# A change to a kernel

A Trainium2 kernel in raw Bass. Each change is traced through the code before it is run; then its result is given, and at the end why.

## The inputs

From the reference program:

~~~python
kernel_name = 'mk_vit_tower_postln_d1_tok_img256_r4_fcc871'
~~~

The reference program's inputs, by name, type and shape:

~~~text
x: float32 [8, 64, 128, 64]
L0_tok_W: float32 [64, 1152]
L0_attn_Q: float32 [8, 64, 64]
L0_attn_E: float32 [8, 64, 64]
L0_ffn_Wr: float32 [64, 8]
L0_ffn_br: float32 [8]
L0_ffn_W1: float32 [8, 64, 64]
L0_ffn_b1: float32 [8, 64]
L0_ffn_g1: float32 [8, 64]
L0_ffn_be1: float32 [8, 64]
L0_ffn_m1: float32 [8, 64]
L0_ffn_v1: float32 [8, 64]
L0_ffn_W2: float32 [8, 64, 64]
L0_ffn_b2: float32 [8, 64]
L0_ffn_g2: float32 [8, 64]
L0_ffn_be2: float32 [8, 64]
L0_ffn_m2: float32 [8, 64]
L0_ffn_v2: float32 [8, 64]
L0_ffn_Wo: float32 [8, 64, 64]
L0_ffn_bo: float32 [8, 64]
~~~

## The kernel

This version passes the check below. Parts that the changes do not touch are left out, as marked.

~~~python
from contextlib import ExitStack
import concourse.bass as bass
from concourse import mybir
B, C, T, V = 8, 64, 128, 64
PATCH, STRIDE = 16, 8
NPATCH = T // STRIDE
FREQ = PATCH // 2 + 1
GF = 2 * FREQ
D = 64
NTOK = V * NPATCH
CH = 128
NC = NTOK // CH
HEADS = 8
HP = HEADS // 2
EXP = 8
EP = EXP // 2
# ... lines 17 to 19 left out
QS = 4
NPAR = 10
LN_EPS = 1e-5
BN_EPS = 1e-3
def build(nc, x, tok_w, att_q, att_e, wr, br, w1, b1, g1, be1, m1, v1, w2, b2, g2, be2, m2, v2, wo, bo,
          dft, ident_in, mask_in, sel_in, fold_in, out):
    f32, f32r = mybir.dt.float32, mybir.dt.float32r
    ALU, ACT, AX = mybir.AluOpType, mybir.ActivationFunctionType, mybir.AxisListType
    ctx = ExitStack()
    with ctx:
        def sb(name, shape, dt=f32, into=ctx):
            return into.enter_context(nc.sbuf_tensor(name, shape, dt))
        def sem(name):
            return ctx.enter_context(nc.semaphore(name))
        ident = sb("ident", [128, 128])
# ... lines 35 to 46 left out
        par_rows = sb("par_rows", [NPAR * EP, 128])
        par = sb("par", [128, NPAR, EP])
        bn_scale = sb("bn_scale", [128, 2, EP])
        bn_bias = sb("bn_bias", [128, 2, EP])
        bn_tmp = sb("bn_tmp", [128, 2, EP])
        eps_ln = sb("eps_ln", [128, 1])
        eps_bn = sb("eps_bn", [128, 1])
# ... lines 54 to 61 left out
        with ExitStack() as early:
            xring = sb("xring", [128, 4, NPATCH, QS * V], into=early)
        x1t_hi = sb("x1t_hi", [128, NC, B, CH], f32r)
        x1t_lo = sb("x1t_lo", [128, NC, B, CH], f32r)
        with ExitStack() as att:
            h_t = sb("h_t", [128, B // 2, NTOK], into=att)
            q_stack = sb("q_stack", [128, HEADS * D], f32r, into=att)
            e_t = sb("e_t", [128, HP, D], into=att)
            s_f = sb("s_f", [128, GB, CH], into=att)
            s_hi = sb("s_hi", [128, 2, GB, CH], f32r, into=att)
            s_lo = sb("s_lo", [128, 2, GB, CH], f32r, into=att)
            s_tok = sb("s_tok", [128, 2, GB, 2, D], into=att)
            with ExitStack() as prep:
                a_w = sb("a_w", [128, 2, QS, D], into=prep)
                a_pad = sb("a_pad", [128, D], into=prep)
                dft_sb = sb("dft_sb", [GF, 2, 2 * QS], into=prep)
                x_edge = sb("x_edge", [128, B, V], into=prep)
                wg = sb("wg", [GF, D, C], into=prep)
                w2_diag = sb("w2_diag", [128, EP, 128], into=prep)
                nat = sb("nat", [128, HEADS * D], into=prep)
                nat2 = sb("nat2", [128, HEADS * D], into=prep)
                split_hi = sb("split_hi", [128, HEADS * D], f32r, into=prep)
                e_nat = sb("e_nat", [D, HP, 2 * D], into=prep)
            q_hi = sb("q_hi", [128, 2, HP, GB, CH], f32r, into=att)
            q_lo = sb("q_lo", [128, 2, HP, GB, CH], f32r, into=att)
            o_sb = sb("o_sb", [128, 2, 2, HP, CH], into=att)
            w_t = sb("w_t", [128, HP, GB, CH], into=att)
            r_t = sb("r_t", [128, GB, CH], into=att)
            g_sum = sb("g_sum", [128, B, D], into=att)
            g_hi = sb("g_hi", [128, B, 128], f32r, into=att)
            g_lo = sb("g_lo", [128, B, 128], f32r, into=att)
        with ExitStack() as ffn:
            sel_sb = sb("sel_sb", [EXP, EP * 128], into=ffn)
            w_bc = sb("w_bc", [128, EP, NTOK], into=ffn)
# ... lines 96 to 100 left out
            wbo = sb("wbo", [128, NC, D], into=ffn)
            h2r = sb("h2r", [128, 2, GT], into=ffn)
            h1 = sb("h1", [128, 2, GT], into=ffn)
            h1_hi = sb("h1_hi", [128, 2, EP, GT], f32r, into=ffn)
            h1_lo = sb("h1_lo", [128, 2, EP, GT], f32r, into=ffn)
            y_t = sb("y_t", [128, GT], into=ffn)
# ... lines 107 to 113 stand in the diff
        par_loaded, w2_loaded, small_loaded = sem("par_loaded"), sem("w2_loaded"), sem("small_loaded")
        stored = [sem(f"stored{i}") for i in range(2)]
        w2_zeroed, fills, g_zeroed = sem("w2_zeroed"), sem("fills"), sem("g_zeroed")
        a_mm, a_ready, e_t_mm, e_t_ready, par_mm, par_ready = (sem("a_mm"), sem("a_ready"), sem("e_t_mm"),
                                                             sem("e_t_ready"), sem("par_mm"), sem("par_ready"))
        qs_hi_done, qs_top_done, qs_ready = sem("qs_hi_done"), sem("qs_top_done"), sem("qs_ready")
        ws_hi_done, ws_ready, bn_step, bn_sqrt, bn_ready = (sem("ws_hi_done"), sem("ws_ready"), sem("bn_step"),
                                                            sem("bn_sqrt"), sem("bn_ready"))
        tok_mm, ht_act, ht_dve = sem("tok_mm"), sem("ht_act"), sem("ht_dve")
        w2_split = sem("w2_split")
        r_mm, r_done, fold_mm, y_mm, yt_done, yfold_mm = [
            sem(n) for n in ("r_mm", "r_done", "fold_mm", "y_mm", "yt_done", "yfold_mm")]
        rs_done = sem("rs_done")
        h1h_done, h1l_done = sem("h1h_done"), sem("h1l_done")
        sf_done, sh_done, sl_done = sem("sf_done"), sem("sh_done"), sem("sl_done")
        q_mm, qh_done, ql_done = sem("q_mm"), sem("qh_done"), sem("ql_done")
        st_mm, st_done = sem("st_mm"), sem("st_done")
        score_mm, o_done, w_mm, wt_done = sem("score_mm"), sem("o_done"), sem("w_mm"), sem("wt_done")
        g_mm, gsum_done, gh_done, gl_done = sem("g_mm"), sem("gsum_done"), sem("gh_done"), sem("gl_done")
        ln_y, ln_sum, ln_mean, ln_xm, ln_sq, ln_var, ln_std, ln_rstd = [
            sem(n) for n in ("ln_y", "ln_sum", "ln_mean", "ln_xm", "ln_sq", "ln_var", "ln_std", "ln_rstd")]
        xs_done, x1_done, feat_done = sem("xs_done"), sem("x1_done"), sem("feat_done")
        xt_mm, xth_done, xtl_done = sem("xt_mm"), sem("xth_done"), sem("xtl_done")
        sqrt_table, sel_loaded = sem("sqrt_table"), sem("sel_loaded")
        feat_part, ft_mm, ft_done, lg_mm, soft, gate_exp = (sem("feat_part"), sem("ft_mm"), sem("ft_done"),
                                                           sem("lg_mm"), sem("soft"), sem("gate_exp"))
        gt_mm, gt_done, wb_mm, wb_done, wbo_mm, wbo_done, x1b_done = (
            sem("gt_mm"), sem("gt_done"), sem("wb_mm"), sem("wb_done"), sem("wbo_mm"), sem("wbo_done"),
            sem("x1b_done"))
        z1_mm, h1_done, z2_mm, h2r_done, h2w_done = (sem("z1_mm"), sem("h1_done"), sem("z2_mm"), sem("h2r_done"),
                                                     sem("h2w_done"))
        o_y, o_sum, o_mean, o_xm, o_sq, o_var, o_std, o_rstd, o_ready = [
            sem(n) for n in ("o_y", "o_sum", "o_mean", "o_xm", "o_sq", "o_var", "o_std", "o_rstd", "o_ready")]
# ... lines 147 to 152 left out
        def bank3(i, a):
            return bank[i][:, :].rearrange("p (a b) -> p a b", a=a)
        slots = [xring[:, s, :, :].rearrange("p m (s v) -> p m s v", s=QS) for s in range(4)]
# ... lines 156 to 158 left out
        TOK_TURN, Q_TURN, G_TURN, X_TURN, TURNS = 0, 1, 5, 6, 7
        def turn_bank(bh, turn):
            return (4, 7)[(bh * TURNS + turn) % 2]
        block = ctx.enter_context(nc.Block())
        @block.sync
        def _(sp):
# ... lines 165 to 182 stand in the diff
            def store(m, c, bh):
                sp.wait_ge(o_ready, m + 1)
                sp.dma_start(group(out_v, bh, c), o_ln[:, bh, :, :]).then_inc(stored[bh], 16)
            with sp.Fori(0, NC) as c:
                for bh in range(2):
                    store(2 * c + bh, c, bh)
            for bh in range(2):
                sp.wait_ge(stored[bh], 16 * NC)
        @block.gpsimd
        def _(pool):
            nc.gpsimd.memset(w2_diag[:, :, :], 0.0).then_inc(w2_zeroed, 1)
            nc.gpsimd.memset(eps_ln[:, :], LN_EPS).then_inc(fills, 1)
            nc.gpsimd.memset(eps_bn[:, :], BN_EPS).then_inc(fills, 1)
# ... lines 196 to 199 left out
            nc.gpsimd.memset(par[:, 0, :], 0.0).then_inc(xtl_done, 1)
            def s_low(m, bh, own):
# ... lines 202 to 204 left out
                nc.gpsimd.tensor_tensor(s_lo[:, bh, :, :], s_f[:, :, :], s_hi[:, bh, :, :],
                                        ALU.subtract).then_inc(sl_done, 1)
            def g_low(m, bh, own):
                bs = slice(GB * bh, GB * bh + GB)
                pool.wait_ge(gh_done, 2 * m + 2)
                pool.wait_ge(*own)
                for half in range(2):
# ... lines 212 to 214 left out
                    nc.gpsimd.tensor_tensor(g_lo[blk, bs, blk], g_sum[blk, bs, :], g_hi[blk, bs, blk],
                                            ALU.subtract).then_inc(gl_done, 1)
# ... lines 217 to 272 left out
        def _(act):
            act.dma_start(ident[:, :], ident_in).then_inc(const_loaded, 16)
            act.dma_start(mask[:, :], mask_in).then_inc(const_loaded, 16)
            act.dma_start(fold[:, :], fold_in).then_inc(const_loaded, 16)
            for h2 in range(2):
                src = att_e[HP * h2:HP * h2 + HP].rearrange("hp i j -> i hp j")
                act.dma_start(e_nat[:, :, D * h2:D * h2 + D], src).then_inc(e_loaded, 16)
            nat_v = nat[:, :].rearrange("p (hp h2 j) -> p hp h2 j", hp=HP, h2=2)
            for half in range(2):
                rows = slice(64 * half, 64 * half + 64)
                for h2 in range(2):
                    act.dma_start(nat_v[rows, :, h2, :],
                                  att_q[HP * h2:HP * h2 + HP].rearrange("hp i j -> i hp j")).then_inc(q_loaded, 16)
                act.dma_start(nat2[rows, :].rearrange("p (e h) -> p e h", e=EXP),
                              w1.rearrange("e d h -> d e h")).then_inc(w1_loaded, 16)
            for n, p in enumerate((b1, g1, be1, m1, v1, b2, g2, be2, m2, v2)):
                act.dma_start(par_rows[EP * n:EP * n + EP, :],
                              p.rearrange("(ep e2) h -> ep (e2 h)", e2=2)).then_inc(par_loaded, 16)
            act.wait_ge(w2_zeroed, 1)
            w2_v = w2.rearrange("(ep e2) h k -> e2 h ep k", e2=2)
            for e2 in range(2):
                blk = slice(64 * e2, 64 * e2 + 64)
                act.dma_start(w2_diag[blk, :, blk], w2_v[e2]).then_inc(w2_loaded, 16)
# ... lines 296 to 299 left out
            act.wait_ge(q_loaded, 64)
            nc.scalar.activation(split_hi[:, :], nat[:, :], ACT.Copy).then_inc(qs_hi_done, 1)
            nc.scalar.activation(q_stack[0:64, :], nat[0:64, :], ACT.Copy).then_inc(qs_top_done, 1)
            act.wait_ge(w1_loaded, 32)
            act.wait_ge(qs_ready, 1)
            nc.scalar.activation(split_hi[:, :], nat2[:, :], ACT.Copy).then_inc(ws_hi_done, 1)
# ... lines 306 to 321 stand in the diff
                    act.wait_ge(score_mm, 8 * m - 8)
                nc.scalar.activation(s_hi[:, bh, :, :], s_f[:, :, :], ACT.Copy).then_inc(sh_done, 1)
            def q_high(m, bh, hp, free):
                act.wait_ge(q_mm, 4 * m + hp + 1)
                if free and hp == 0:
                    act.wait_ge(w_mm, 4 * m - 4)
                nc.scalar.activation(q_hi[:, bh, hp, :, :], bank3(turn_bank(1 - bh, Q_TURN + hp), GB),
                                     ACT.Copy).then_inc(qh_done, 1)
            def s_tokens(m, bh, free):
# ... lines 331 to 334 left out
                tok = bank[turn_bank(1 - bh, TOK_TURN)][:, 0:GB * D].rearrange("p (a b) -> p a b", a=GB)
                nc.scalar.activation(s_tok[:, bh, :, :, :], tok.unsqueeze(2).broadcast_to((128, GB, 2, D)),
                                     ACT.Copy).then_inc(st_done, 1)
            def w_copy(m, k, bh, u, free):
# ... lines 339 to 341 left out
                nc.scalar.activation(w_t[:, :, u, :], bank3(w_bank, HP), ACT.Copy).then_inc(wt_done, 1)
            def r_copy(m):
                act.wait_ge(r_mm, m + 1)
                nc.scalar.activation(r_t[:, :, :], bank3(r_bank, GB), ACT.Copy).then_inc(r_done, 1)
            def keep_x1(m, c, bh):
                act.wait_ge(xs_done, m + 1)
                nc.scalar.activation(group(x1, bh, c), xs[:, :, 0, :], ACT.Copy).then_inc(x1_done, 1)
            def g_high(m, bh):
# ... lines 350 to 352 left out
                for half in range(2):
                    blk = slice(64 * half, 64 * half + 64)
                    nc.scalar.activation(g_hi[blk, bs, blk], g_sum[blk, bs, :], ACT.Copy).then_inc(gh_done, 1)
            def x_high(m, c, bh, at):
                act.wait_ge(xt_mm, m + 1)
                nc.scalar.activation(group(x1t_hi, bh, c), bank3(at, GB), ACT.Copy).then_inc(xth_done, 1)
# ... lines 359 to 361 left out
            def ln_sqrt(m, s_var, s_std):
                act.wait_ge(s_var, m + 1)
                nc.scalar.activation(std_ln[:, :], var_ln[:, :], ACT.Sqrt, bias=eps_ln[:, :],
                                     scale=1.0 / D).then_inc(s_std, 1)
            def step(c, bh, kind):
# ... lines 367 to 370 left out
                for u in range(GB):
# ... lines 372 to 378 left out
                    if ahead and u < 3:
                        q_high(m + 1, 1 - bh, (0, 1, 3)[u], prev)
# ... lines 381 to 383 left out
                    if ahead and u == 1:
                        q_high(m + 1, 1 - bh, 2, prev)
                    if prev and u == 1 and ahead:
                        g_high(m - 1, 1 - bh)
                    if kind != "last" and u == 2:
                        s_high(m + 2, bh, True)
                    if late and u == 2:
# ... lines 391 to 401 stand in the diff
            with act.Fori(1, NC - 1) as c:
                for bh in range(2):
                    step(c, bh, "mid")
            for bh in range(2):
                step(NC - 1, bh, "last")
            def hidden1(m, ep, free):
# ... lines 408 to 410 left out
                nc.scalar.activation(h1[:, ep % 2, :], bank[z1_bank[ep % 2]][:, :], ACT.Relu,
                                     bias=bn_bias[:, 0, ep:ep + 1], scale=bn_scale[:, 0, ep:ep + 1]).then_inc(h1_done, 1)
            def features(i, a, b):
                act.wait_ge(ft_mm, b)
                at = CH * (a - i * NC // 2)
                nc.scalar.activation(feat_t[:, CH * a:CH * b], bank[feat_bank[i]][0:D, at:at + CH * (b - a)], ACT.Copy,
                                     scale=1.0 / B).then_inc(ft_done, 1)
            r_copy(NG - 1)
            ln_sqrt(NG - 2, ln_var, ln_std)
            act.wait_ge(bn_ready, 2)
# ... lines 421 to 436 left out
            nc.scalar.activation(std_ln[:, :], red[:, 2, 0:GB], ACT.Sqrt).then_inc(sqrt_table, 1)
            for i in range(2):
                act.wait_ge(gt_mm, 4 * i + 4)
                nc.scalar.activation(gate_t[:, GT * i:GT * i + GT], bank[feat_bank[i]][0:EXP, :], ACT.Copy).then_inc(gt_done, 1)
# ... lines 441 to 446 left out
            def hidden2(m, ep, free):
# ... lines 448 to 450 left out
                nc.scalar.activation(h2r[:, ep % 2, :], bank[z2_bank[ep % 2]][:, :], ACT.Relu,
                                     bias=bn_bias[:, 1, ep:ep + 1], scale=bn_scale[:, 1, ep:ep + 1]).then_inc(h2r_done, 1)
            def y_copy(m):
                act.wait_ge(y_mm, m + 1)
                nc.scalar.activation(y_t[:, :], bank[yt_bank][:, :], ACT.Copy).then_inc(yt_done, 1)
            def expert_step(c, bh, kind):
                m = 2 * c + bh
                prev = not (kind == "first" and bh == 0)
                for ep in range(EP):
# ... lines 460 to 464 left out
                    if not prev:
                        if ep == 0:
                            act.wait_ge(wbo_mm, NC)
                            nc.scalar.activation(wbo[:, :, :], bank3(y_bank, NC), ACT.Copy).then_inc(wbo_done, 1)
                        gate_rows(EP + ep)
# ... lines 470 to 479 left out
                expert_step(NC - 1, bh, "last")
            ln_square(NG - 2, o_xm, o_sq)
            ln_sqrt(NG - 2, o_var, o_std)
            y_copy(NG - 1)
            ln_square(NG - 1, o_xm, o_sq)
# ... lines 485 to 500 stand in the diff
            dve.wait_ge(w1_loaded, 32)
            dve.wait_ge(ws_hi_done, 1)
            nc.vector.tensor_tensor(w1_stack[64:128, :], nat2[64:128, :], split_hi[64:128, :], ALU.subtract).then_inc(ws_ready, 1)
# ... lines 504 to 528 stand in the diff
                    dve.wait_ge(sl_done, m)
                for j in range(2):
                    src = h_t[64 * j:64 * j + 64, 2 * bh:2 * bh + 2, bass.ds(c * CH, CH)]
                    for half in range(2):
                        dst = s_f[64 * half:64 * half + 64, :, :].rearrange("p (a j) t -> p j a t", j=2)
                        last = nc.vector.tensor_copy(dst[:, j], src)
                last.then_inc(sf_done, 1)
            def q_low(m, bh, hp):
                dve.wait_ge(qh_done, 4 * m + hp + 1)
                nc.vector.tensor_tensor(q_lo[:, bh, hp, :, :], bank3(turn_bank(1 - bh, Q_TURN + hp), GB),
                                        q_hi[:, bh, hp, :, :], ALU.subtract).then_inc(ql_done, 1)
            def mask_scores(k, par_k, free):
                if free:
                    dve.wait_ge(w_mm, k - 1)
                for h2 in range(2):
                    dve.wait_ge(score_mm, 2 * k + h2 + 1)
                    nc.vector.tensor_tensor(o_sb[:, par_k, h2, :, :], bank3(score_bank[2 * par_k + h2], HP),
                                            mask[:, :].unsqueeze(1).broadcast_to((128, HP, CH)),
                                            ALU.mult).then_inc(o_done, 1)
            def ln_first(m, s, y, free):
                nc.vector.tensor_reduce(sum_ln[:, :], y, AX.X, ALU.add).then_inc(s["sum"], 1)
                dve.wait_ge(s["sum"], m + 1)
                nc.vector.tensor_scalar(mean_ln[:, :], sum_ln[:, :], 1.0 / D, None, ALU.mult).then_inc(s["mean"], 1)
# ... lines 552 to 554 left out
                nc.vector.tensor_tensor(xm_ln[:, :, :], y, per_token(mean_ln[:, :]),
                                        ALU.subtract).then_inc(s["xm"], 1)
            def ln_var_sum(m, s):
                dve.wait_ge(s["sq"], m + 1)
                nc.vector.tensor_reduce(var_ln[:, :], y_ln[:, :, :], AX.X, ALU.add).then_inc(s["var"], 1)
            def ln_reciprocal(m, s):
                dve.wait_ge(s["std"], m + 1)
                nc.vector.reciprocal(rstd_ln[:, :], std_ln[:, :]).then_inc(s["rstd"], 1)
            ln1 = dict(sum=ln_sum, mean=ln_mean, xm=ln_xm, sq=ln_sq, var=ln_var, std=ln_std, rstd=ln_rstd)
            ln2 = dict(sum=o_sum, mean=o_mean, xm=o_xm, sq=o_sq, var=o_var, std=o_std, rstd=o_rstd)
            def add_tokens(m, c, bh):
                dve.wait_ge(r_done, m + 1)
                for j in range(2):
                    at = r_t[64 * j:64 * j + 64, :, :].rearrange("p (a j) t -> p j a t", j=2)[:, j]
# ... lines 569 to 574 left out
            def g_add(m, bh, free):
# ... lines 576 to 579 left out
                nc.vector.tensor_tensor(g_sum[:, bs, :], g_sum[:, bs, :],
                                        bank[turn_bank(bh, G_TURN)][:, 0:GB * D].rearrange("p (a b) -> p a b", a=GB),
                                        ALU.add).then_inc(gsum_done, 1)
            def feature_sum(m, c, bh):
                dve.wait_ge(xs_done, m + 1)
                rows = xs[:, :, 0, :].rearrange("p b d -> p d b")
                at = feat[:, bass.ds(c, 1), :].rearrange("p a d -> p (a d)")
                if bh == 0:
                    nc.vector.tensor_reduce(at, rows, AX.X, ALU.add).then_inc(feat_done, 1)
                else:
                    nc.vector.tensor_reduce(feat_half[:, :], rows, AX.X, ALU.add).then_inc(feat_part, 1)
                    dve.wait_ge(feat_part, c + 1)
                    nc.vector.tensor_tensor(at, at, feat_half[:, :], ALU.add).then_inc(feat_done, 1)
            def x_low(m, c, bh, at):
                dve.wait_ge(xth_done, m + 1)
                nc.vector.tensor_tensor(group(x1t_lo, bh, c), bank3(at, GB), group(x1t_hi, bh, c),
                                        ALU.subtract).then_inc(xtl_done, 1)
            def step(c, bh, kind):
# ... lines 598 to 601 left out
                for u in range(GB):
                    k = 4 * m + u
                    if ahead or u < GB - 1:
                        mask_scores(k + 1, (u + 1) % 2, prev or u >= 1)
# ... lines 606 to 609 left out
                    if kind != "last" and u == 1:
                        s_stage(m + 2, c + 1, bh, True)
                    if ahead and u < 3:
                        q_low(m + 1, 1 - bh, (0, 1, 3)[u])
                    if ahead and u == 1:
                        q_low(m + 1, 1 - bh, 2)
                    if prev and u == 2:
                        center(m - 1, late)
                    if kind != "last" and u == 3:
                        g_add(m, bh, kind != "first" or bh == 1)
                    if prev and u == 3:
                        ln_var_sum(m - 1, ln1)
# ... lines 622 to 635 stand in the diff
                for bh in range(2):
                    step(c, bh, "mid")
            for bh in range(2):
                step(NC - 1, bh, "last")
            def hidden1_high(m, bh, ep, free):
                dve.wait_ge(h1_done, 4 * m + ep + 1)
# ... lines 642 to 659 left out
            ps_lg = bank[logit_bank][:, 0:NC * EXP].rearrange("p (c e) -> p c e", e=EXP)
            nc.vector.tensor_tensor(logit[:, :, :], ps_lg, br_sb[:, :].unsqueeze(1).broadcast_to((128, NC, EXP)),
                                    ALU.add).then_inc(soft, 1)
            dve.wait_ge(soft, 1)
            nc.vector.tensor_reduce(red[:, 0, :], logit[:, :, :], AX.X, ALU.max).then_inc(soft, 1)
            dve.wait_ge(soft, 2)
            nc.vector.tensor_tensor(logit[:, :, :], logit[:, :, :],
                                    red[:, 0, :].unsqueeze(2).broadcast_to((128, NC, EXP)), ALU.subtract).then_inc(soft, 1)
            dve.wait_ge(gate_exp, 1)
            nc.vector.tensor_reduce(red[:, 1, :], gate[:, :, :], AX.X, ALU.add).then_inc(soft, 1)
            dve.wait_ge(soft, 4)
            nc.vector.reciprocal(red[:, 2, :], red[:, 1, :]).then_inc(soft, 1)
            dve.wait_ge(soft, 5)
            nc.vector.tensor_tensor(gate[:, :, :], gate[:, :, :],
                                    red[:, 2, :].unsqueeze(2).broadcast_to((128, NC, EXP)), ALU.mult).then_inc(soft, 1)
# ... lines 675 to 692 left out
            def out_scale(m, c, bh, free):
# ... lines 694 to 697 left out
                nc.vector.tensor_tensor(o_ln[:, bh, :, :], xm_ln[:, :, :], per_token(rstd_ln[:, :]),
                                        ALU.mult).then_inc(o_ready, 1)
# ... lines 700 to 714 left out
            dve.wait_ge(wb_done, EP)
            for bh in range(2):
                expert_step(0, bh, "first")
            dve.wait_ge(wb_done, 2 * EP)
# ... lines 719 to 728 left out
                ln_var_sum(m, ln2)
                out_scale(m, NC - 1, m % 2, True)
        @block.tensor
        def _(pe):
            def mm(o, lhs_t, rhs, start=True, stop=True):
                return nc.tensor.matmul(o, lhs_t, rhs, start=start, stop=stop, skip_group_check=True)
# ... lines 735 to 778 stand in the diff
                mm(o, q_stack[:, cols], s_hi[:, bh, :, :], stop=False)
                mm(o, q_stack[:, cols], s_lo[:, bh, :, :], start=False).then_inc(q_mm, 1)
            def transposes(bh):
                for u in range(GB):
                    last = nc.tensor.transpose(bank[turn_bank(1 - bh, TOK_TURN)][:, D * u:D * u + D], s_f[0:D, u, :],
                                               ident[0:D, 0:D])
                last.then_inc(st_mm, 1)
            def scores(k, bh, u, free):
                for h2 in range(2):
                    rows = slice(64 * h2, 64 * h2 + 64)
                    if free:
                        pe.wait_ge(o_done, 2 * k - 3 + h2)
                    o = bank[score_bank[2 * (u % 2) + h2]][:, :]
                    mm(o, s_hi[rows, bh, u, :], q_hi[rows, bh, :, u, :], stop=False)
                    mm(o, s_hi[rows, bh, u, :], q_lo[rows, bh, :, u, :], start=False, stop=False)
                    mm(o, s_lo[rows, bh, u, :], q_hi[rows, bh, :, u, :], start=False).then_inc(score_mm, 1)
            def values(m, k, bh, u, kind):
# ... lines 796 to 798 left out
                if inter:
# ... lines 800 to 802 left out
                    mm(bank[w_bank][:, :], g_hi[:, b, :], q_hi[:, bh, :, u, :], stop=False)
                    mm(bank[w_bank][:, :], g_hi[:, b, :], q_lo[:, bh, :, u, :], start=False, stop=False)
                    mm(bank[w_bank][:, :], g_lo[:, b, :], q_hi[:, bh, :, u, :], start=False, stop=False)
                if u == 0:
                    pe.wait_ge(st_done, m + 1)
# ... lines 808 to 817 left out
            def outputs(m, bh, free):
# ... lines 819 to 821 left out
                for hp in range(HP):
                    half = hp % 2
# ... lines 824 to 839 left out
            def step(c, bh, kind):
# ... lines 841 to 844 left out
                for u in range(GB):
                    k = 4 * m + u
                    if ahead or u < GB - 1:
                        if u == GB - 1:
                            pe.wait_ge(ql_done, 4 * m + 8)
                        scores(k + 1, bh if u < GB - 1 else 1 - bh, (u + 1) % GB, prev or u >= 1)
                    if ahead and u == 0:
                        pe.wait_ge(sf_done, m + 2)
# ... lines 853 to 856 left out
                    if ahead and u == 0:
                        transposes(1 - bh)
                        pe.wait_ge(sl_done, m + 2)
                        if late:
                            pe.wait_ge(xtl_done, m - 1)
                        queries(m + 1, 1 - bh, 0)
                    if ahead and u == 1:
                        pe.wait_ge(st_done, m + 2)
                        queries(m + 1, 1 - bh, 1)
                    if ahead and u == 2:
                        pe.wait_ge(ql_done, 4 * m + 6)
                        queries(m + 1, 1 - bh, 3)
                    values(m, k, bh, u, kind)
                    if ahead and u == 1:
                        pe.wait_ge(ql_done, 4 * m + 5)
                        queries(m + 1, 1 - bh, 2)
                    if prev and u == 1:
                        fold_r(m - 1)
                    if kind != "last" and u == 2:
                        pe.wait_ge(ql_done, 4 * m + 7)
# ... lines 877 to 897 stand in the diff
                for bh in range(2):
                    step(c, bh, "mid")
            for bh in range(2):
                step(NC - 1, bh, "last")
            def layer1(m, c, bh, ep, free):
                if free or ep >= 2:
                    pe.wait_ge(h1_done, 4 * m + ep - 1)
                o = bank[z1_bank[ep % 2]][:, :]
                cols = slice(128 * ep, 128 * ep + 128)
                mm(o, w1_stack[:, cols], group(x1t_hi, bh, c), stop=False)
                mm(o, w1_stack[:, cols], group(x1t_lo, bh, c), start=False).then_inc(z1_mm, 1)
            def features(a, b):
                pe.wait_ge(feat_done, 2 * b)
                for c in range(a, b):
                    at = CH * (c % (NC // 2))
                    nc.tensor.transpose(bank[feat_bank[2 * c // NC]][0:D, at:at + CH], feat[:, c, :],
                                        ident[:, :]).then_inc(ft_mm, 1)
            def logits(a, b, done):
                pe.wait_ge(ft_done, done)
                for c in range(a, b):
                    mm(bank[logit_bank][:, EXP * c:EXP * c + EXP], feat_t[:, CH * c:CH * c + CH],
# ... lines 919 to 926 left out
            pe.wait_ge(xtl_done, NG - 2)
# ... lines 928 to 934 left out
            pe.wait_ge(xtl_done, NG - 1)
# ... lines 936 to 939 left out
            for c in range(NC):
                at = CH * (c % (NC // 2))
# ... lines 942 to 945 left out
            def gate_rows(i):
                if i >= 2:
                    pe.wait_ge(wb_done, i - 1)
                ep, half = i % EP, i // EP
# ... lines 950 to 961 left out
            def layer3(m, bh, free):
# ... lines 963 to 965 left out
                for ep in range(EP):
                    half = ep % 2
# ... lines 968 to 1007 left out
def _constants():
# ... lines 1009 to 1012 left out
    ident = np.eye(128)
# ... lines 1014 to 1031 left out
~~~

## The check

Each version is built for the chip and then run in the instruction-level simulator with its race detector on. The run must end, and the outputs must be finite and agree with the reference within bounds. A version can fail by a data race, a semaphore race, a deadlock, NaN or inf, wrong values, a read of memory that it has not written, or a refusal by the build. The simulator fills memory that was never written with NaN and refuses most reads of bytes that still belong to an earlier tile.

## Change 1, to the kernel above

~~~diff
--- before.py
+++ after.py
@@ -107,7 +107,7 @@
             h2w = sb("h2w", [128, 2, EP, GT], into=ffn)
             o_ln = sb("o_ln", [128, 2, GB, D], into=ffn)
         bank = [ctx.enter_context(nc.psum_tensor(f"bank{i}", [128, 512], f32)) for i in range(8)]
-        x_loaded = [sem(f"x_loaded{i}") for i in range(4)]
+        x_loaded = [[sem(f"x_loaded{i}_{part}") for part in range(2)] for i in range(4)]
         edge_loaded, wg_loaded, dft_loaded = sem("edge_loaded"), sem("wg_loaded"), sem("dft_loaded")
         const_loaded, q_loaded, e_loaded, w1_loaded = (sem("const_loaded"), sem("q_loaded"), sem("e_loaded"),
                                                        sem("w1_loaded"))
@@ -165,18 +165,20 @@
             with nc.allow_non_contiguous_dma(reason="64-channel rows of the tokenizer weight"):
                 sp.dma_start(wg[:, :, :], tok_w.rearrange("o (g c) -> g o c", c=C)).then_inc(wg_loaded, 16)
             sp.dma_start(dft_sb[:, :, :], dft).then_inc(dft_loaded, 16)
-            def load_x(b):
-                if b >= 4:
-                    sp.wait_ge(tok_mm, 4 * ((b - 4) // 2 + 1))
-                src = x[b].rearrange("c (m h s) v -> h c m (s v)", h=2, s=QS)
-                for half in range(2):
-                    sp.dma_start(xring[64 * half:64 * half + 64, b % 4, :, :], src[half]).then_inc(x_loaded[b % 4], 16)
-            load_x(0)
-            for half in range(2):
-                sp.dma_start(x_edge[64 * half:64 * half + 64, :, :],
-                             x[:, :, T - 1, :].rearrange("b c v -> c b v")).then_inc(edge_loaded, 16)
-            for b in range(1, B):
-                load_x(b)
+            parts = (slice(0, NPATCH // 2 + 1), slice(NPATCH // 2 + 1, NPATCH))
+            for p in range(B // 2):
+                if p >= 2:
+                    sp.wait_ge(tok_mm, 4 * (p - 1))
+                for part, blocks in enumerate(parts):
+                    for b in (2 * p, 2 * p + 1):
+                        src = x[b].rearrange("c (m h s) v -> h c m (s v)", h=2, s=QS)
+                        for half in range(2):
+                            sp.dma_start(xring[64 * half:64 * half + 64, b % 4, blocks, :],
+                                         src[half][:, blocks, :]).then_inc(x_loaded[b % 4][part], 16)
+                    if p == 0 and part == 0:
+                        for half in range(2):
+                            sp.dma_start(x_edge[64 * half:64 * half + 64, :, :],
+                                         x[:, :, T - 1, :].rearrange("b c v -> c b v")).then_inc(edge_loaded, 16)
             sp.wait_ge(rs_done, NG)
             sp.dma_start(sel_sb[:, :], sel_in).then_inc(sel_loaded, 16)
             out_v = out.rearrange("b (c p) d -> p c b d", p=CH)
@@ -306,16 +308,6 @@
             nc.scalar.activation(w1_stack[0:64, :], nat2[0:64, :], ACT.Copy).then_inc(ws_hi_done, 1)
             act.wait_ge(w2_loaded, 32)
             nc.scalar.activation(w2_hi[:, :, :], w2_diag[:, :, :], ACT.Copy).then_inc(w2_split, 1)
-            act.wait_ge(par_ready, 1)
-            act.wait_ge(fills, 2)
-            for n in range(2):
-                nc.scalar.activation(bn_tmp[:, n, :], par[:, 5 * n + 4, :], ACT.Sqrt, bias=eps_bn[:, :]).then_inc(bn_sqrt, 1)
-            hv = h_t[:, :, :].rearrange("p b (v n) -> p b n v", n=NPATCH)
-            for p in range(B // 2):
-                for g in range(2):
-                    act.wait_ge(tok_mm, 4 * p + 2 * g + 2)
-                    nc.scalar.activation(hv[0:64, p, 8 * g:8 * g + 8, :], bank3(2 * (p % 2) + g, 8)[0:64],
-                                         ACT.Copy).then_inc(ht_act, 1)
             def s_high(m, bh, free):
                 act.wait_ge(sf_done, m + 1)
                 if free:
@@ -391,11 +383,29 @@
                         keep_x1(m - 2, c - 1, bh)
                     if late and u == 3:
                         x_high(m - 2, c - 1, bh, turn_bank(bh, X_TURN))
+            hv = h_t[:, :, :].rearrange("p b (v n) -> p b n v", n=NPATCH)
+            def tokens(p, g):
+                act.wait_ge(tok_mm, 4 * p + 2 * g + 2)
+                nc.scalar.activation(hv[0:64, p, 8 * g:8 * g + 8, :], bank3(2 * (p % 2) + g, 8)[0:64],
+                                     ACT.Copy).then_inc(ht_act, 1)
+            for p in range(2):
+                for g in range(2):
+                    tokens(p, g)
             act.wait_ge(g_zeroed, 3)
             s_high(0, 0, False)
+            act.wait_ge(par_ready, 1)
+            act.wait_ge(fills, 2)
+            for n in range(2):
+                nc.scalar.activation(bn_tmp[:, n, :], par[:, 5 * n + 4, :], ACT.Sqrt, bias=eps_bn[:, :]).then_inc(bn_sqrt, 1)
+            tokens(2, 0)
             s_tokens(0, 0, False)
-            for hp in range(HP):
-                q_high(0, 0, hp, False)
+            q_high(0, 0, 0, False)
+            q_high(0, 0, 1, False)
+            tokens(2, 1)
+            q_high(0, 0, 2, False)
+            q_high(0, 0, 3, False)
+            tokens(3, 0)
+            tokens(3, 1)
             s_high(1, 1, False)
             for bh in range(2):
                 step(0, bh, "first")
@@ -485,16 +495,15 @@
             ln_sqrt(NG - 1, o_var, o_std)
         @block.vector
         def _(dve):
-            dve.wait_ge(a_mm, 2)
-            psa = bank[4][:, :].rearrange("p (o k) -> p k o", k=2 * QS)
-            nc.vector.tensor_copy(a_w[:, :, :, :].rearrange("p q s o -> p (q s) o"), psa).then_inc(a_ready, 1)
-            nc.vector.tensor_reduce(a_pad[:, :], bank[4][:, :].rearrange("p (o k) -> p o k", k=2 * QS)[:, :, QS:2 * QS],
-                                    AX.X, ALU.add).then_inc(a_ready, 1)
-            dve.wait_ge(e_t_mm, 1)
-            nc.vector.tensor_copy(e_t[:, :, :], bank[6][:, 0:HP * D].rearrange("p (a b) -> p a b", a=HP)).then_inc(e_t_ready, 1)
-            dve.wait_ge(par_mm, 1)
-            dve.wait_ge(xtl_done, 1)
-            nc.vector.tensor_copy(par[:, :, :].rearrange("p n e -> p (n e)"), bank[5][:, 0:NPAR * EP]).then_inc(par_ready, 1)
+            dve.wait_ge(a_mm, 1)
+            for i in range(2):
+                src = bank[4 + i][0:64, :].rearrange("p (o h k) -> p h k o", h=2, k=2 * QS)
+                for half in range(2):
+                    at = a_w[64 * half:64 * half + 64, :, :, D // 2 * i:D // 2 * i + D // 2]
+                    nc.vector.tensor_copy(at.rearrange("p q s o -> p (q s) o"), src[:, half]).then_inc(a_ready, 1)
+            dve.wait_ge(a_ready, 4)
+            nc.vector.tensor_reduce(a_pad[:, :], a_w[:, 1, :, :].rearrange("p s o -> p o s"), AX.X,
+                                    ALU.add).then_inc(a_ready, 1)
             dve.wait_ge(q_loaded, 64)
             dve.wait_ge(qs_hi_done, 1)
             nc.vector.tensor_tensor(q_stack[64:128, :], nat[64:128, :], split_hi[64:128, :], ALU.subtract).then_inc(qs_ready, 1)
@@ -504,25 +513,6 @@
             dve.wait_ge(w2_split, 1)
             dve.wait_ge(w2_loaded, 32)
             nc.vector.tensor_tensor(w2_lo[:, :, :], w2_diag[:, :, :], w2_hi[:, :, :], ALU.subtract).then_inc(w2_split, 1)
-            dve.wait_ge(bn_sqrt, 2)
-            dve.wait_ge(par_ready, 1)
-            nc.vector.reciprocal(bn_scale[:, :, :], bn_tmp[:, :, :]).then_inc(bn_step, 1)
-            for n in range(2):
-                dve.wait_ge(bn_step, 4 * n + 1)
-                nc.vector.tensor_tensor(bn_scale[:, n, :], bn_scale[:, n, :], par[:, 5 * n + 1, :], ALU.mult).then_inc(bn_step, 1)
-                nc.vector.tensor_tensor(bn_bias[:, n, :], par[:, 5 * n, :], par[:, 5 * n + 3, :], ALU.subtract).then_inc(bn_step, 1)
-                dve.wait_ge(bn_step, 4 * n + 3)
-                nc.vector.tensor_tensor(bn_bias[:, n, :], bn_bias[:, n, :], bn_scale[:, n, :], ALU.mult).then_inc(bn_step, 1)
-                dve.wait_ge(bn_step, 4 * n + 4)
-                nc.vector.tensor_tensor(bn_bias[:, n, :], bn_bias[:, n, :], par[:, 5 * n + 2, :], ALU.add).then_inc(bn_step, 1)
-            dve.wait_ge(bn_step, 9)
-            nc.vector.tensor_copy(bn_tmp[:, 0, :], bn_bias[:, 0, :]).then_inc(bn_ready, 2)
-            hv = h_t[:, :, :].rearrange("p b (v n) -> p b n v", n=NPATCH)
-            for p in range(B // 2):
-                for g in range(2):
-                    dve.wait_ge(tok_mm, 4 * p + 2 * g + 2)
-                    nc.vector.tensor_copy(hv[64:128, p, 8 * g:8 * g + 8, :],
-                                          bank3(2 * (p % 2) + g, 8)[64:128]).then_inc(ht_dve, 1)
             def s_stage(m, c, bh, free):
                 if free:
                     dve.wait_ge(st_mm, m)
@@ -622,14 +612,49 @@
                     if late and u == 3:
                         feature_sum(m - 2, c - 1, bh)
                         x_low(m - 2, c - 1, bh, turn_bank(bh, X_TURN))
+            hv = h_t[:, :, :].rearrange("p b (v n) -> p b n v", n=NPATCH)
+            def tokens(p, g):
+                dve.wait_ge(tok_mm, 4 * p + 2 * g + 2)
+                nc.vector.tensor_copy(hv[64:128, p, 8 * g:8 * g + 8, :],
+                                      bank3(2 * (p % 2) + g, 8)[64:128]).then_inc(ht_dve, 1)
+            tokens(0, 0)
+            tokens(0, 1)
+            dve.wait_ge(e_t_mm, 1)
+            nc.vector.tensor_copy(e_t[:, :, :], bank[6][:, 0:HP * D].rearrange("p (a b) -> p a b", a=HP)).then_inc(e_t_ready, 1)
+            tokens(1, 0)
+            tokens(1, 1)
+            dve.wait_ge(ht_dve, B // 2)
+            dve.wait_ge(ht_act, B // 2)
+            s_stage(0, 0, 0, False)
+            dve.wait_ge(par_mm, 1)
+            dve.wait_ge(xtl_done, 1)
+            nc.vector.tensor_copy(par[:, :, :].rearrange("p n e -> p (n e)"), bank[5][:, 0:NPAR * EP]).then_inc(par_ready, 1)
+            dve.wait_ge(bn_sqrt, 2)
+            dve.wait_ge(par_ready, 1)
+            nc.vector.reciprocal(bn_scale[:, :, :], bn_tmp[:, :, :]).then_inc(bn_step, 1)
+            for n in range(2):
+                dve.wait_ge(bn_step, 4 * n + 1)
+                nc.vector.tensor_tensor(bn_scale[:, n, :], bn_scale[:, n, :], par[:, 5 * n + 1, :], ALU.mult).then_inc(bn_step, 1)
+                nc.vector.tensor_tensor(bn_bias[:, n, :], par[:, 5 * n, :], par[:, 5 * n + 3, :], ALU.subtract).then_inc(bn_step, 1)
+                dve.wait_ge(bn_step, 4 * n + 3)
+                nc.vector.tensor_tensor(bn_bias[:, n, :], bn_bias[:, n, :], bn_scale[:, n, :], ALU.mult).then_inc(bn_step, 1)
+                dve.wait_ge(bn_step, 4 * n + 4)
+                nc.vector.tensor_tensor(bn_bias[:, n, :], bn_bias[:, n, :], par[:, 5 * n + 2, :], ALU.add).then_inc(bn_step, 1)
+            dve.wait_ge(bn_step, 9)
+            nc.vector.tensor_copy(bn_tmp[:, 0, :], bn_bias[:, 0, :]).then_inc(bn_ready, 2)
+            dve.wait_ge(const_loaded, 48)
+            tokens(2, 0)
+            q_low(0, 0, 0)
+            q_low(0, 0, 1)
+            tokens(2, 1)
+            q_low(0, 0, 2)
+            q_low(0, 0, 3)
+            tokens(3, 0)
+            mask_scores(0, 0, False)
+            tokens(3, 1)
             dve.wait_ge(ht_dve, B)
             dve.wait_ge(ht_act, B)
-            s_stage(0, 0, 0, False)
-            dve.wait_ge(const_loaded, 48)
-            for hp in range(HP):
-                q_low(0, 0, hp)
             s_stage(1, 0, 1, True)
-            mask_scores(0, 0, False)
             for bh in range(2):
                 step(0, bh, "first")
             with dve.Fori(1, NC - 1) as c:
@@ -735,44 +760,32 @@
             pe.wait_ge(wg_loaded, 16)
             pe.wait_ge(dft_loaded, 16)
             for o in range(D):
-                for half in range(2):
-                    last = mm(bank[4][64 * half:64 * half + 64, 2 * QS * o:2 * QS * (o + 1)], wg[:, o, :],
-                              dft_sb[:, half, :])
-                    if o == D - 1:
-                        last.then_inc(a_mm, 1)
-            pe.wait_ge(const_loaded, 48)
-            pe.wait_ge(e_loaded, 32)
-            for hp in range(HP):
-                last = nc.tensor.transpose(bank[6][:, D * hp:D * hp + D], e_nat[:, hp, :], ident[0:D, 0:D])
-            last.then_inc(e_t_mm, 1)
-            pe.wait_ge(par_loaded, 16 * NPAR)
-            nc.tensor.transpose(bank[5][:, 0:NPAR * EP], par_rows[:, :], ident[0:NPAR * EP, 0:NPAR * EP]).then_inc(par_mm, 1)
-            pe.wait_ge(a_ready, 2)
-            for p in range(B // 2):
-                for j in range(2):
-                    b = 2 * p + j
-                    pe.wait_ge(x_loaded[b % 4], 32 * (b // 4 + 1))
-                for g in range(2):
-                    if p >= 2:
-                        pe.wait_ge(ht_act, 2 * (p - 2) + g + 1)
-                        pe.wait_ge(ht_dve, 2 * (p - 2) + g + 1)
-                    ps = bank3(2 * (p % 2) + g, 8)
-                    for q in range(2):
-                        n = 8 if q == 0 or g == 0 else 7
-                        for s in range(QS):
-                            for j in range(2):
-                                b = 2 * p + j
-                                last = mm(ps[64 * j:64 * j + 64, 0:n, :], a_w[:, q, s, :],
-                                          slots[b % 4][:, 8 * g + q:8 * g + q + n, s, :], start=(q + s == 0),
-                                          stop=(g == 0 and q == 1 and s == QS - 1))
-                                if g == 0 and q == 1 and s == QS - 1:
-                                    last.then_inc(tok_mm, 1)
-                    if g == 1:
-                        if p == 0:
-                            pe.wait_ge(edge_loaded, 32)
+                last = mm(bank[4 + 2 * o // D][0:64, 4 * QS * (o % (D // 2)):4 * QS * (o % (D // 2) + 1)], wg[:, o, :],
+                          dft_sb[:, :, :].rearrange("g h k -> g (h k)"))
+            last.then_inc(a_mm, 1)
+            def tokens(p, g):
+                for b in (2 * p, 2 * p + 1):
+                    pe.wait_ge(x_loaded[b % 4][g], 32 * (b // 4 + 1))
+                if p >= 2:
+                    pe.wait_ge(ht_act, 2 * (p - 2) + g + 1)
+                    pe.wait_ge(ht_dve, 2 * (p - 2) + g + 1)
+                ps = bank3(2 * (p % 2) + g, 8)
+                for q in range(2):
+                    n = 8 if q == 0 or g == 0 else 7
+                    for s in range(QS):
                         for j in range(2):
-                            mm(ps[64 * j:64 * j + 64, 7, :], a_pad[:, :], x_edge[:, 2 * p + j, :],
-                               start=False).then_inc(tok_mm, 1)
+                            end = g == 0 and q == 1 and s == QS - 1
+                            last = mm(ps[64 * j:64 * j + 64, 0:n, :], a_w[:, q, s, :],
+                                      slots[(2 * p + j) % 4][:, 8 * g + q:8 * g + q + n, s, :], start=(q + s == 0),
+                                      stop=end)
+                            if end:
+                                last.then_inc(tok_mm, 1)
+                if g == 1:
+                    if p == 0:
+                        pe.wait_ge(edge_loaded, 32)
+                    for j in range(2):
+                        mm(ps[64 * j:64 * j + 64, 7, :], a_pad[:, :], x_edge[:, 2 * p + j, :],
+                           start=False).then_inc(tok_mm, 1)
             def queries(m, bh, hp):
                 cols = slice(128 * hp, 128 * hp + 128)
                 o = bank[turn_bank(1 - bh, Q_TURN + hp)][:, :]
@@ -877,21 +890,41 @@
                         state(bh)
                     if late and u == 3:
                         x_transposes(m - 2, turn_bank(bh, X_TURN))
+            pe.wait_ge(a_ready, 5)
+            tokens(0, 0)
+            tokens(0, 1)
+            pe.wait_ge(const_loaded, 48)
+            pe.wait_ge(e_loaded, 32)
+            for hp in range(HP):
+                last = nc.tensor.transpose(bank[6][:, D * hp:D * hp + D], e_nat[:, hp, :], ident[0:D, 0:D])
+            last.then_inc(e_t_mm, 1)
+            tokens(1, 0)
+            tokens(1, 1)
+            pe.wait_ge(par_loaded, 16 * NPAR)
+            nc.tensor.transpose(bank[5][:, 0:NPAR * EP], par_rows[:, :], ident[0:NPAR * EP, 0:NPAR * EP]).then_inc(par_mm, 1)
+            tokens(2, 0)
+            pe.wait_ge(sf_done, 1)
+            transposes(0)
             pe.wait_ge(qs_ready, 1)
             pe.wait_ge(qs_top_done, 1)
+            pe.wait_ge(sl_done, 1)
+            queries(0, 0, 0)
+            pe.wait_ge(st_done, 1)
+            queries(0, 0, 1)
+            tokens(2, 1)
+            for hp in range(2, HP):
+                pe.wait_ge(ql_done, hp - 1)
+                queries(0, 0, hp)
+            tokens(3, 0)
+            pe.wait_ge(ql_done, HP)
+            pe.wait_ge(ht_act, B - 2)
+            pe.wait_ge(ht_dve, B - 2)
+            scores(0, 0, 0, False)
+            tokens(3, 1)
+            pe.wait_ge(ht_act, B)
+            pe.wait_ge(ht_dve, B)
             pe.wait_ge(e_t_ready, 1)
             pe.wait_ge(par_ready, 1)
-            pe.wait_ge(sf_done, 1)
-            transposes(0)
-            pe.wait_ge(sl_done, 1)
-            for hp in range(HP):
-                if hp == 1:
-                    pe.wait_ge(st_done, 1)
-                if hp >= 2:
-                    pe.wait_ge(ql_done, hp - 1)
-                queries(0, 0, hp)
-            pe.wait_ge(ql_done, HP)
-            scores(0, 0, 0, False)
             for bh in range(2):
                 step(0, bh, "first")
             with pe.Fori(1, NC - 1) as c:
~~~

### Trace

1. The diff, in order.
- `x_loaded` becomes 4×2 semaphores.
- SP loads x in pairs of batches, split into m blocks 0..8 and 9..15, with `x_edge` after the first part.
- ACT: the Sqrt pair and the `h_t` copies move next to `s_high`, `s_tokens` and `q_high`.
- DVE: `a_w` comes from banks 4 and 5 at 0:64; `a_pad` comes from `a_w`; `e_t`, `par`, BN, `tokens`, `q_low` and `mask_scores` are reordered.
- PE: one tokenizer-weight matmul per `o`; `tokens(p, g)` is interleaved with `e_t`, `par`, `transposes`, `queries` and `scores`.

2. Loads. NPATCH is 128 // 8 = 16, so the parts are 0:9 and 9:16. `tokens(p, 0)` reads `8 * g + q` up to block 8, which part 0 holds. `tokens(p, 1)` reads 8..15; block 8 was awaited by `tokens(p, 0)` earlier on PE. Each semaphore gets 2×16 = 32 per batch, against `32 * (b // 4 + 1)`. Could a refill overwrite a live slot or feed a wait early? For p=2 SP waits for `tok_mm` 4, and p=0 gives 2 + 2. For p=3 it waits for 8. Refills therefore follow the last reads, and the waits need complete counts.

3. Weights. For o=0..31 the output is `bank[4]` columns 16·o to 16·o+16, ending at 512; o=32..63 does the same in bank 5. No group accumulates, so each `start` clearing bits in its bank harms nothing. `a_mm` sits on the last matmul, and the Trainium skill's TensorE page says matmuls complete in program order, so `dve.wait_ge(a_mm, 1)` covers both banks. The "p (o h k) -> p h k o" view yields, per half, 8 × 32 elements, matching the `a_w` slice (q s) × 32. PSUM is the only tensor input of each copy. `dve.wait_ge(a_ready, 4)` precedes the `a_pad` reduction, which sums q=1 over s as before. PE waits for 5. Shapes and counts agree.

4. Could the waits form a cycle?
- PE: `tokens(0,*)`, `e_t`, `tokens(1,*)`, `par`, `tokens(2,0)`, which needs only `ht_act` and `ht_dve` at 1.
- DVE copies four token groups, stages s(0), then takes `par` (`par_mm` already comes from PE; `xtl_done` 1 from the pool memset).
- ACT passes `s_high(0, 0, False)` on `sf_done` 1, then `par_ready`, then gives `bn_sqrt` 2, freeing DVE.
- PE runs `transposes(0)` and `queries(0,0,0)` on `sl_done` 1; ACT does `s_tokens` and gives `st_done` 1; PE goes to hp=1 and `tokens(2, 1)`.
- q hp=2 needs `ql_done` 1, hp=3 needs 2; DVE has both before `tokens(2, 1)`.

Every wait has an earlier supplier, so no deadlock appears.

5. PSUM for the interleaved part. Token banks are `2 * (p % 2) + g`: p=2 takes 0 and 1, p=3 takes 2 and 3. `transposes(0)` uses turn_bank(1, 0): (7+0)%2 = 1, bank 7. Queries hp=0..3 use turn_bank(1, 1+hp): banks 4, 7, 4, 7. Bank 4 was drained under `a_ready` 5; bank 7 is handed over by `st_done` 1; reuse at hp=2, 3 follows `ql_done` 1 and 2. The `score_bank` tuple is left out; `scores(0, 0, 0, False)` waits for `ht_act` and `ht_dve` at B - 2 = 6, which frees banks 0 and 1 after p=2. Whether those are its banks is unseen.

6. `h_t` reads. `s_stage(0, 0, 0, False)` reads pairs 0:2, written by p=0 and 1 and awaited by `ht_dve` and `ht_act` at B // 2 = 4. `s_stage(1, 0, 1, True)` still waits for 8. Closed.

7. SBUF lifetimes, since `queries` and `q_high` now run before the last token matmuls. `a_w`, `a_pad` and `x_edge` are entered in `prep`, and `q_hi` is entered after `prep` has closed. Do they share bytes? Without reuse the printed tensors alone need `xring` 64 KiB + `x1t_hi`/`x1t_lo` 64 + the `att` head about 33 + `prep` about 30 + `q_hi` to `g_lo` about 60, over the roughly 208 KiB that the Trainium skill's SBUF page calls usable. So closed contexts are reused.

8. Offsets from the `prep` base per partition: `a_w` 2·4·64·4 = 2048 B at 0..2047; `a_pad` 256 B at 2048..2303; `dft_sb` 64 B to 2367; `x_edge` 2048 B at 2368..4415; `wg` 16384 B at 4416..20799. With GB = 4 (`h_t` and the slices use B // 2), `q_hi` is 2·4·4·128·4 = 16384 B from the same base. `q_hi[:, 0, 0]` covers 0..2047, all of `a_w`; `q_hi[:, 0, 1]` covers 2048..4095, `a_pad` and most of `x_edge`. `q_lo` bh=0 hp=0 begins at 16384, inside the dead `wg`. `o_sb` begins at 32768, past `prep`, so `mask_scores(0, 0, False)` harms none of it.

9. Is there an order between the `q_hi` write and the remaining `a_w` reads? ACT's `q_high(0, 0, 0, False)` waits only for `q_mm` 1, from `queries(0, 0, 0)`. PE then issues `queries(0, 0, 1)` and `tokens(2, 1)`, whose matmuls take `a_w[:, q, s, :]` as stationary operand. `tokens(2, 1)` waits for `x_loaded`, `ht_act` 2 and `ht_dve` 2, none of which follows `q_high`; nor does ACT wait for `tok_mm` before writing. PE and ACT touch the same 2 KiB unordered. Before the change `s_stage(0, 0, 0, False)` followed `ht_dve` B and `ht_act` B, which kept every q write behind every token matmul; that wait now stands after them.

10. Beyond the race, `tokens(3, 0)` comes after `pe.wait_ge(ql_done, hp - 1)` reached 2, so q_hi hp=0 and 1 are already written. It would multiply by q values instead of tokenizer weights, and `tokens(3, 1)` also by a ruined `a_pad` and `x_edge`. On a chip those values would be finite and wrong on every schedule.

11. `xring` shares bytes with `x1t_hi` and `x1t_lo`, but those are written in `x_high` and `x_low`, behind PE transposes issued after `tokens(3, 1)`. Nothing there.

12. Ranking: the unordered pair of step 9 is met first, between `q_high(0, 0, 0, False)` and `tokens(2, 1)`, before the reads of step 10. With the race detector on, the forecast is a data race on the bytes `a_w` shares with `q_hi`.

Verdict before the run: it fails with a data race (chance of passing: 5 in 100).

### Result

The version failed with a data race.

~~~text
RaceCondition: Single-core race (core 0)
READ(a_w) without proper synchronization with prior op WRITE(q_hi) which is Activation instruction #42, but this READ is only synchronized with Activation instructions through #41.
Prior Instruction I-397 : ACT Activation wait:S[q_mm]>=1 out=[dt.float32r@q_hi_set:[[4096, 128], [1, 512]]] in=[dt.float32@bank4_set:[[512, 128], [1, 512]], 0, 1, 0] func=ActivationFunctionType.Copy  update:S[qh_done]++1
Current Instruction I-2089 :  PE Matmult wait:S[ht_dve]>=2 out=[dt.float32@bank1_set:[[512, 64], [1, 512]]] in=[dt.float32@xring_set+2048:[[16384, 128], [256, 8], [1, 64]], dt.float32@a_w_set:[[512, 128], [1, 64]]] start_tensor_calc=True stop_tensor_calc=False tile_size=(128, 64) tile_position=(0, 0) 
~~~

## Trying a fix

Step 9 found this: Activation #42 writes `q_hi` after `q_mm` 1, while I-2089 in `tokens(2, 1)` still reads aliased `a_w`. A wait would undo the interleaving; `a_w`, `a_pad` and `x_edge` need bytes outside `q_hi`. The end of `att` leaves its other offsets alone.

~~~diff
--- before.py
+++ after.py
@@ -73,8 +73,5 @@
             s_tok = sb("s_tok", [128, 2, GB, 2, D], into=att)
             with ExitStack() as prep:
-                a_w = sb("a_w", [128, 2, QS, D], into=prep)
-                a_pad = sb("a_pad", [128, D], into=prep)
                 dft_sb = sb("dft_sb", [GF, 2, 2 * QS], into=prep)
-                x_edge = sb("x_edge", [128, B, V], into=prep)
                 wg = sb("wg", [GF, D, C], into=prep)
                 w2_diag = sb("w2_diag", [128, EP, 128], into=prep)
@@ -91,4 +88,7 @@
             g_hi = sb("g_hi", [128, B, 128], f32r, into=att)
             g_lo = sb("g_lo", [128, B, 128], f32r, into=att)
+            a_w = sb("a_w", [128, 2, QS, D], into=att)
+            a_pad = sb("a_pad", [128, D], into=att)
+            x_edge = sb("x_edge", [128, B, V], into=att)
         with ExitStack() as ffn:
             sel_sb = sb("sel_sb", [EXP, EP * 128], into=ffn)
~~~

The token operands now stay intact through `tokens(3, 1)`. The cost is 4352 bytes per partition above a printed total near 157 KiB, plus resident tensors that are partly left out; it likely fits. The rest of `prep` moves down, so `q_lo` covers `w2_diag`, `nat` and `nat2` sooner, but their reads precede the `qh_done` chain. The hidden `score_bank` order is the other risk. A pass is likely. Chance of passing: 85 in 100.

The patched version passed the check.

The run confirms that this layout passes the simulator's check; the patched version was not run on a chip. The patch cures the fault: the token operands no longer share bytes with `q_hi` or any other printed `att` tensor, and no wait was added. It gives up 4352 bytes per partition of reuse, and the interleaving stays. The guess that the left-out resident tensors leave room held.

## Why change 1 failed

The rule comes from the code and the message: two tensors whose scopes give them the same bytes need an order, carried by semaphores where the engines differ, between the last access of the one to the shared bytes and the first write of the other to them. Before the change that order came from PE's program order, with all token matmuls ahead of `queries(0, 0, 0)`, and from `s_stage(0, 0, 0, False)` standing behind `ht_dve` and `ht_act` at B.

By the code a chip would be harmed (not run): `tokens(3, 0)` always follows the overwrite of `a_w`.

The trace in hindsight. Steps 7 to 9 decided it, with the right cause and pair; the message's `q_hi` row of 4096 elements confirms the assumed GB = 4.

One statement about the fault is false, in step 9: "nor does ACT wait for `tok_mm` before writing". ACT's `tokens(2, 0)` stands before `q_high(0, 0, 0, False)` and waits for `tok_mm` 10; what is missing for the reported pair is 12, the count for `tokens(2, 1)`. The later token matmuls that read `a_w` end only at 16, and a wait for 16 before `q_high(0, 0, 0, False)` would deadlock in this order, because PE waits for `ql_done` 2 before `tokens(3, 0)`. The finding survives. Step 4's "needs only `ht_act` and `ht_dve` at 1" is also too narrow: `tokens(2, 0)` waits for `x_loaded` at 64 as well, which SP supplies after `tok_mm` 4, so no cycle follows.

Step 10's second fault, `tokens(3, 0)` and `tokens(3, 1)` using overwritten operands, is real by the code, but no run showed it; the patched version lacks it, since `a_w`, `a_pad` and `x_edge` moved. Step 5 left the score banks open because `score_bank` is not printed; the pass of the patched version, which leaves that code alone, shows no fault there in the simulator.

To carry over. When work is interleaved across phases in raw Bass, compute the byte ranges of buffers whose allocation scopes closed earlier and check that each late access of the old tensor is ordered before the new tensor's first write to the bytes that the two share.
